# A change to a kernel

A Trainium2 kernel in raw Bass. Each change is traced through the code before it is run; then its result is given, and at the end why.

## The inputs

From the reference program:

~~~python
kernel_name = 'mk_perceiver_d2_seqx_r4_350da2'
~~~

The reference program's inputs, by name, type and shape:

~~~text
x: float32 [16, 64, 256]
ctx_1024: float32 [16, 1601, 256]
L0_xattn_wq: float32 [256, 256]
L0_xattn_bq: float32 [256]
L0_xattn_wk: float32 [256, 256]
L0_xattn_bk: float32 [256]
L0_xattn_wv: float32 [256, 256]
L0_xattn_bv: float32 [256]
L0_xattn_wo: float32 [256, 256]
L0_xattn_bo: float32 [256]
L0_attn_context: float32 [2, 512, 192]
L0_attn_Wq: float32 [256, 1024]
L0_attn_Wk: float32 [192, 1024]
L0_attn_Wv: float32 [192, 1024]
L0_attn_Wout: float32 [1024, 256]
L0_attn_bout: float32 [256]
L0_ffn_gate_w1: float32 [256, 256]
L0_ffn_gate_b1: float32 [256]
L0_ffn_gate_w2: float32 [8, 256]
L0_ffn_gate_b2: float32 [8]
L0_ffn_W1: float32 [1024, 256]
L0_ffn_b1: float32 [1024]
L0_ffn_W2: float32 [256, 1024]
L0_ffn_b2: float32 [256]
L0_ffn_TW1: float32 [8, 1024, 256]
L0_ffn_Tb1: float32 [8, 1024]
L0_ffn_TW2: float32 [8, 256, 1024]
L0_ffn_Tb2: float32 [8, 256]
L1_xattn_Wq: float32 [256, 256]
L1_xattn_bq: float32 [256]
L1_xattn_Wk: float32 [16, 256]
L1_xattn_bk: float32 [16]
L1_xattn_Wv: float32 [16, 256]
L1_xattn_bv: float32 [16]
L1_xattn_Wo: float32 [256, 256]
L1_xattn_bo: float32 [256]
L1_attn_Wq: float32 [256, 256]
L1_attn_bq: float32 [256]
L1_attn_Wk: float32 [256, 256]
L1_attn_bk: float32 [256]
L1_attn_Wv: float32 [256, 256]
L1_attn_bv: float32 [256]
L1_attn_Wo: float32 [256, 256]
L1_attn_bo: float32 [256]
L1_attn_slopes: float32 [16]
L1_ffn_ln1_w: float32 [256]
L1_ffn_ln2_w: float32 [256]
L1_ffn_Wq: float32 [256, 256]
L1_ffn_Wk: float32 [256, 64]
L1_ffn_Wv: float32 [256, 64]
L1_ffn_Wo: float32 [256, 256]
L1_ffn_Wr: float32 [256, 8]
L1_ffn_Wg: float32 [8, 256, 512]
L1_ffn_Wu: float32 [8, 256, 512]
L1_ffn_Wd: float32 [8, 512, 256]
~~~

## The kernel

This version passes the check below. Parts that the changes do not touch are left out, as marked.

~~~python
from contextlib import ExitStack, contextmanager
import numpy as np
import concourse.bass as bass
from concourse import mybir
F32 = mybir.dt.float32
I32 = mybir.dt.int32
ALU = mybir.AluOpType
ACT = mybir.ActivationFunctionType
AX = mybir.AxisListType.X
P = 128
BATCH, SEQ, DIM = 16, 64, 256
TOKENS = BATCH * SEQ
TILES = TOKENS // P
CHUNKS = DIM // P
BANK = 512
HALVES = TOKENS // BANK
HEADS, HEAD_DIM = 16, 16
PAIRS = HEADS // 2
GROUP_PAIRS = 4
GROUPS = 2
GROUP_HEADS = 8
KEYS = 1601
# ... lines 23 to 27 left out
class Core:
# ... lines 29 to 44 left out
    def banks(self, stack, name, n):
        return stack.enter_context(self.nc.psum_tensor(name, [P, n, BANK], F32))
    def sem(self, stack, name):
        semaphore = stack.enter_context(self.nc.semaphore(name))
        self.counted.append(semaphore.num)
        return semaphore
# ... lines 51 to 60 left out
def norm_block(core, name, src, dst, dst_t, centered, feature_scale=None):
    nc = core.nc
    with ExitStack() as stack:
# ... lines 64 to 75 left out
        with core.block() as block:
# ... lines 77 to 119 left out
            def _(act):
                act.wait_ge(spread_ready, 1)
                nc.scalar.activation(spread[:, 1], spread[:, 0], ACT.Sqrt).then_inc(root_ready, 1)
                for half in range(HALVES if dst_t is not None else 0):
                    act.wait_ge(turned_ready, half + 1)
                    for c in range(CHUNKS):
                        scale = 1.0 if feature_scale is None else feature_scale[:, c:c + 1]
                        nc.scalar.activation(dst_t[:, c, half * BANK:(half + 1) * BANK],
                                             turned[:, HALVES * c + half, :], ACT.Copy if feature_scale is None else ACT.Identity,
                                             scale=scale)
def dense_block(core, name, tasks, copies=()):
    nc = core.nc
    units = 4
    with ExitStack() as stack:
        psum = core.banks(stack, f"{name}_psum", 2 * units)
# ... lines 135 to 140 left out
        with core.block() as block:
# ... lines 142 to 148 left out
            def _(pe):
                for i, (products, _, on) in enumerate(tasks):
                    if i >= units:
                        pe.wait_ge(moved[tasks[i - units][2]], moved_count(i - units))
                    u = 2 * (i % units)
# ... lines 154 to 157 left out
            def _(dve):
# ... lines 159 to 163 left out
                for i, (_, move, on) in enumerate(tasks):
                    if on == "dve":
                        dve.wait_ge(products_ready, i + 1)
                        move(psum[:, 2 * (i % units):2 * (i % units) + 2, :], step).then_inc(moved["dve"], 1)
            @block.scalar
            def _(act):
                for i, (_, move, on) in enumerate(tasks):
                    if on == "act":
                        act.wait_ge(products_ready, i + 1)
                        move(psum[:, 2 * (i % units):2 * (i % units) + 2, :], None).then_inc(moved["act"], 1)
def feature_products(weights, m, src_t, chunks=CHUNKS, rows=P, cols=P):
    return [(lambda u, h=h: u[0:cols, h, :], weights[:, k, m * cols:(m + 1) * cols],
             src_t[:, k, h * BANK:(h + 1) * BANK], k == 0, k == chunks - 1)
            for h in range(HALVES) for k in range(chunks)]
def project_feature_major(core, name, jobs):
    nc = core.nc
    tasks = []
    for weights, m_tiles, src_t, dst, bias, relu in jobs:
        for m in range(m_tiles):
            def move_dve(unit, step, m=m, dst=dst, bias=bias, relu=relu):
                out = dst[:, m, :].rearrange("p (h n) -> p h n", h=HALVES)
                if bias is None:
                    return nc.vector.tensor_copy(out, unit)
                if relu:
                    return nc.vector.tensor_scalar(out, unit, bias[:, m:m + 1], 0.0, ALU.add, ALU.max)
                return nc.vector.tensor_scalar(out, unit, bias[:, m:m + 1], None, ALU.add)
            def move_act(unit, step, m=m, dst=dst, bias=bias, relu=relu):
                out = dst[:, m, :].rearrange("p (h n) -> p h n", h=HALVES)
                func = ACT.Relu if relu else (ACT.Copy if bias is None else ACT.Identity)
                return nc.scalar.activation(out, unit, func, bias=0.0 if bias is None else bias[:, m:m + 1])
            on = ("dve", "act")[len(tasks) % 2]
            tasks.append((feature_products(weights, m, src_t), move_dve if on == "dve" else move_act, on))
    dense_block(core, name, tasks)
def add_projection(core, name, heads_t, chunks, weights, x):
    nc = core.nc
    tasks = []
    for t in range(TILES):
        products = [(lambda u: u[:, 0, 0:DIM], heads_t[:, k, t * P:(t + 1) * P], weights[:, k, :],
                     k == 0, k == chunks - 1) for k in range(chunks)]
        def move(unit, step, t=t):
            return nc.vector.tensor_tensor(x[:, t, :], unit[:, 0, 0:DIM], x[:, t, :], ALU.add)
        tasks.append((products, move, "dve"))
    dense_block(core, name, tasks)
A_COLS = 2 * BANK
K_STARTS = list(range(0, KEYS, BANK))
EVEN_KEYS = KEYS + KEYS % 2
# ... lines 210 to 212 left out
def cross_attention(core):
    nc, dram, x = core.nc, core.dram, core.x
    scratch = nc.dram_tensor("q0_scratch", [2, GROUPS, P, TOKENS], F32, kind="Internal").ap()
    layer = "L0_xattn"
    with ExitStack() as outer:
# ... lines 218 to 221 left out
        bk, bv = sb(outer, "bk", [P, GROUPS]), sb(outer, "bv", [P, GROUPS])
        heads_t = sb(outer, "heads_t", [P, GROUPS, TOKENS])
        with ExitStack() as inner:
            wq, bq, bo = sb(inner, "wq", [P, CHUNKS, DIM]), sb(inner, "bq", [P, GROUPS]), sb(inner, "bo", [P, DIM])
            xn, xn_t = sb(inner, "xn", [P, TILES, DIM]), sb(inner, "xn_t", [P, CHUNKS, TOKENS])
            q_t = sb(inner, "q_t", [P, GROUPS, TOKENS])
            parts = [sb(inner, f"q_part{i}", [P, GROUPS, TOKENS], F32R) for i in range(2)]
# ... lines 229 to 232 left out
                   (w_shared[:], dram["L1_xattn_wkv"]), (b_shared[:], dram["L1_xattn_bkv"])])
            norm_block(core, f"{layer}_norm", x, xn, xn_t, True)
            project_feature_major(core, f"{layer}_q", [(wq, GROUPS, xn_t, q_t, bq, False)])
            split_queries_block(core, layer, inner, q_t, parts, scratch, bo)
        cross_attention_block(core, layer, wk, wv, bk, bv, w_shared, b_shared, scratch, heads_t)
        add_projection(core, f"{layer}_out", heads_t, CHUNKS, wo, x)
def split_queries_block(core, name, stack, q_t, parts, scratch, bo):
    nc, x = core.nc, core.x
    high_done = core.sem(stack, f"{name}_high_done")
    low_done = core.sem(stack, f"{name}_low_done")
    scratch_stored = core.sem(stack, f"{name}_scratch_stored")
    with core.block() as block:
        @block.vector
        def _(dve):
            nc.vector.tensor_copy(parts[0][:], q_t[:]).then_inc(high_done, 1)
            dve.wait_ge(high_done, 1)
            nc.vector.tensor_tensor(parts[1][:], q_t[:], parts[0][:].bitcast(F32), ALU.subtract).then_inc(low_done, 1)
        @block.gpsimd
        def _(pool):
            nc.gpsimd.tensor_tensor(x[:], x[:], bo[:].unsqueeze(1).to_broadcast([P, TILES, DIM]), ALU.add)
        @block.sync
        def _(sp):
            for i, done in enumerate((high_done, low_done)):
                sp.wait_ge(done, 1)
                sp.dma_start(scratch[i].rearrange("c p n -> p c n"), parts[i][:].bitcast(F32)).then_inc(scratch_stored, 16)
            sp.wait_ge(scratch_stored, 32)
# ... lines 259 to 275 stand in the diff
        def sem(name):
            return core.sem(stack, f"{layer}_{name}")
        ctx = [sb(f"ctx{i}", [P, CHUNKS, EVEN_KEYS]) for i in range(2)]
        k_part = [sb(f"k_part{i}", [P, GROUPS, EVEN_KEYS], F32R) for i in range(2)]
        k_stack = sb("k_stack", [P, PAIRS, EVEN_KEYS], F32R)
        q_stack = [sb(f"q_stack{i}", [P, PAIRS, 2, SEQ], F32R) for i in range(2)]
        v = [sb(f"v{i}", [P, KEY_TILES, DIM]) for i in range(2)]
        probs = [sb(f"probs{i}", [P, KEYS_PADDED]) for i in range(2)]
        probs_t = sb("probs_t", [P, KEY_TILES, GROUP_PAIRS * P])
        maxima = [sb(f"maxima{i}", [P, 4]) for i in range(2)]
        sums = [sb(f"sums{i}", [P, GROUP_PAIRS, 2]) for i in range(2)]
        totals = sb("totals", [P, 2, GROUP_PAIRS])
        pair_mask = sb("pair_mask", [P, PAIR_ROWS])
        fold = sb("fold", [P, SEQ])
        row_scale = sb("row_scale", [P, GROUP_PAIRS, PAIR_ROWS])
        mixed = sb("mixed", [P, 2, SEQ])
        shared_full = sb("shared_full", [P, BANK])
        v_shared = [sb(f"v_shared{i}", [P, KEY_TILES, HEAD_DIM]) for i in range(2)]
        shared_part = [sb(f"shared_part{i}", [P, BANK], F32R) for i in range(2)]
        scores = core.banks(stack, f"{layer}_scores", 4)
        turned = core.banks(stack, f"{layer}_turned", 2)
        projected = core.banks(stack, f"{layer}_projected", 1)
        weighed = core.banks(stack, f"{layer}_weighed", 1)
        scores_flat = scores[:].rearrange("p b n -> p (b n)")
        turned_tiles = turned[:].rearrange("p b (t n) -> p (b t) n", n=P)
        ctx_loaded = [sem(f"ctx_loaded{i}") for i in range(2)]
        q_loaded = [sem(f"q_loaded{i}") for i in range(2)]
        k_stacked = [sem(f"k_stacked{n}") for n in range(PAIRS)]
        zeros_ready = sem("zeros_ready")
        pads_zeroed = sem("pads_zeroed")
        projection_done = sem("projection_done")
        projection_moved = sem("projection_moved")
        shared_rounded = sem("shared_rounded")
        shared_split = sem("shared_split")
        shared_stored = sem("shared_stored")
        values_stored = [sem(f"values_stored{i}") for i in range(2)]
        keys_rounded = sem("keys_rounded")
        keys_split = sem("keys_split")
        scored = sem("scored")
        halves_maxed = sem("halves_maxed")
        bias_ready = sem("bias_ready")
        exps_done = sem("exps_done")
        mask_zeroed = sem("mask_zeroed")
        mask_ready = sem("mask_ready")
        fold_ready = sem("fold_ready")
        sums_added = sem("sums_added")
        sums_inverted = sem("sums_inverted")
        row_scale_ready = sem("row_scale_ready")
        turned_ready = sem("turned_ready")
        turned_moved = sem("turned_moved")
        weighed_ready = sem("weighed_ready")
        mixed_ready = sem("mixed_ready")
        heads_ready = sem("heads_ready")
        def over_batches(body):
            for b in range(BATCH):
                body(b, b % 2, b == 0, b == BATCH - 1)
        with core.block() as block:
            @block.sync
            def _(sp):
# ... lines 335 to 348 left out
                def store_shared(b):
                    sp.wait_ge(shared_split, b + 1)
                    for i in range(2):
                        for c in range(CHUNKS_PER_GROUP):
                            sp.dma_start(core.k1_scratch[b, i, :, c, :],
                                         shared_part[i][PAIR_ROWS * c:PAIR_ROWS * c + HEAD_DIM, :].bitcast(F32)).then_inc(shared_stored, 16)
                def store_values(b, parity):
                    sp.wait_ge(projection_moved, U * (b + 1))
                    sp.dma_start(core.v1_scratch[b], v_shared[parity][:].rearrange("p t d -> p (t d)")).then_inc(values_stored[parity], 16)
                def batch(b, parity, ctx_left, q_left):
                    for n in range(PAIRS):
                        if n % GROUP_PAIRS == 0:
                            sp.wait_ge(keys_split, K_UNITS * (b + 1) + CHUNKS_PER_GROUP * (n // GROUP_PAIRS + 1))
# ... lines 362 to 367 left out
                    if ctx_left:
                        sp.wait_ge(projection_done, U * (b + 2))
# ... lines 370 to 374 left out
                load_q(0, 0)
                load_q(1, 1)
                for n in range(PAIRS):
                    if n % GROUP_PAIRS == 0:
                        sp.wait_ge(keys_split, CHUNKS_PER_GROUP * (n // GROUP_PAIRS + 1))
                    stack_keys(n)
                store_shared(0)
                sp.wait_ge(projection_done, U)
                load_ctx(2, 0)
                store_values(0, 0)
                for b in range(BATCH - 1):
                    batch(b, b % 2, b < BATCH - 3, b < BATCH - 2)
                sp.wait_ge(shared_stored, 2 * CHUNKS_PER_GROUP * 16 * BATCH)
                for i in range(2):
                    sp.wait_ge(values_stored[i], 8 * BATCH)
            @block.gpsimd
            def _(pool):
                for i in range(2):
                    nc.gpsimd.memset(q_stack[i][:].bitcast(F32), 0.0).then_inc(zeros_ready, 1)
                for i in range(2):
                    nc.gpsimd.memset(probs[i][:, KEYS:KEYS_PADDED], 0.0).then_inc(pads_zeroed, 1)
                for i in range(2):
                    nc.gpsimd.memset(v_shared[i][:, KEY_TILES - 1, :], 0.0).then_inc(mask_ready, 1)
                nc.gpsimd.memset(pair_mask[:], 0.0).then_inc(mask_zeroed, 1)
                pool.wait_ge(mask_zeroed, 1)
# ... lines 400 to 407 stand in the diff
                            pool.wait_ge(k_stacked[n], 64 * b)
                    nc.gpsimd.tensor_copy(k_part[0][:, g, s:s + w], k_part[1][:, g, s:s + w].bitcast(F32)).then_inc(keys_rounded, 1)
                    pool.wait_ge(keys_rounded, K_UNITS * b + u + 1)
                    nc.gpsimd.tensor_tensor(k_part[1][:, g, s:s + w], k_part[1][:, g, s:s + w].bitcast(F32),
                                            k_part[0][:, g, s:s + w].bitcast(F32), ALU.subtract).then_inc(keys_split, 1)
                def split_shared(b):
                    pool.wait_ge(projection_moved, U * b + units.index(("shared", 0)) + 1)
                    if b > 0:
                        pool.wait_ge(shared_stored, 2 * CHUNKS_PER_GROUP * 16 * b)
                    nc.gpsimd.tensor_copy(shared_part[0][:], shared_full[:]).then_inc(shared_rounded, 1)
                    pool.wait_ge(shared_rounded, b + 1)
                    nc.gpsimd.tensor_tensor(shared_part[1][:], shared_full[:], shared_part[0][:].bitcast(F32),
                                            ALU.subtract).then_inc(shared_split, 1)
                def batch(b):
                    for what, i in units:
                        if what == "keys":
                            split_keys(b, i)
                        if what == "shared":
                            split_shared(b)
                for b in range(BATCH):
                    batch(b)
            @block.tensor
            def _(pe):
                def project(b, parity, u):
                    if u == 0:
                        pe.wait_ge(ctx_loaded[parity], 8 * (b - parity) + 16)
                    if not (b == 0 and u == 0):
# ... lines 435 to 442 stand in the diff
                    if what == "values":
                        for i, t in enumerate(v_units[n]):
                            rows = P if t < KEY_TILES - 1 else LAST_KEYS
                            for k in range(CHUNKS):
                                last = nc.tensor.matmul(
                                    projected[0:rows, 0, i * DIM:(i + 1) * DIM],
                                    ctx[parity][:, k, t * P:t * P + rows], wv[:, k, :],
                                    start=k == 0, stop=k == CHUNKS - 1)
                    if what == "shared":
                        for k in range(CHUNKS):
                            for c, s in enumerate(K_STARTS):
                                w = min(BANK, EVEN_KEYS - s)
                                last = nc.tensor.matmul(
                                    projected[PAIR_ROWS * c:PAIR_ROWS * (c + 1), 0, 0:w], w_shared[:, k, :], ctx[parity][:, k, s:s + w],
                                    start=k == 0, stop=k == CHUNKS - 1, skip_group_check=True)
                    if what == "turn":
                        for j in range(BANK // P):
                            last = nc.tensor.transpose(projected[:, 0, j * P:(j + 1) * P], shared_full[:, j * P:(j + 1) * P], core.ident[:])
                    last.then_inc(projection_done, 1)
                def score(b, parity, n, half):
                    pair = PAIRS * b + n
                    if half == 0:
                        pe.wait_ge(k_stacked[n], 64 * b + 64)
                    if not (isinstance(b, int) and pair == 0):
                        pe.wait_ge(exps_done, 2 * pair - 1 + half)
                    for s in K_STARTS[2 * half:2 * half + 2]:
                        w = min(BANK, EVEN_KEYS - s)
                        last = nc.tensor.matmul(scores[:, s // BANK, 0:w], q_stack[parity][:, n].rearrange("p h q -> p (h q)"),
                                                k_stack[:, n, s:s + w], start=True, stop=True)
                    last.then_inc(scored, 1)
                def turn(b, n, part):
                    pair = PAIRS * b + n
                    pe.wait_ge(exps_done, 2 * pair + part + 1)
                    if not (isinstance(b, int) and pair == 0 and part == 0):
                        pe.wait_ge(turned_moved, 2 * pair + part)
                    tiles = range(0, 8) if part == 0 else range(8, KEY_TILES)
                    for i, t in enumerate(tiles):
                        last = nc.tensor.transpose(turned_tiles[:, i, :], probs[n % 2][:, t * P:(t + 1) * P], core.ident[:])
# ... lines 481 to 486 stand in the diff
                    for t in range(KEY_TILES):
                        rows = P if t < KEY_TILES - 1 else LAST_KEYS
                        for p in range(GROUP_PAIRS):
                            c = PAIR_ROWS * (GROUP_PAIRS * g + p)
                            last = nc.tensor.matmul(
                                weighed[32 * p:32 * (p + 1), 0, 0:P], v[parity][0:rows, t, c:c + 32],
                                probs_t[0:rows, t, p * P:(p + 1) * P],
                                start=t == 0, stop=t == KEY_TILES - 1, skip_group_check=True)
                    pe.wait_ge(row_scale_ready, group + 1)
                    for p in range(GROUP_PAIRS):
                        last = nc.tensor.matmul(weighed[32 * p:32 * (p + 1), 0, P:P + SEQ], row_scale[:, p, :], fold[:],
                                                start=True, stop=True, skip_group_check=True)
                    last.then_inc(weighed_ready, 1)
                def batch(b, parity, first, last):
# ... lines 501 to 511 stand in the diff
                            weigh(b, parity, 0)
                        if n > 0:
                            turn(b, n - 1, 0)
                        elif not first:
# ... lines 516 to 527 stand in the diff
                over_batches(batch)
                turn(BATCH - 1, PAIRS - 1, 0)
                turn(BATCH - 1, PAIRS - 1, 1)
                weigh(BATCH - 1, 1, 1)
            @block.vector
            def _(dve):
                def move_projection(b, parity, u):
# ... lines 535 to 542 stand in the diff
                        ins = nc.vector.tensor_scalar(k_part[1][:, g, s:s + w].bitcast(F32), projected[:, 0, 0:w], bk[:, g:g + 1], None,
                                                      ALU.add)
                    if what == "values":
                        tiles = v_units[n]
                        full = [t for t in tiles if t < KEY_TILES - 1]
                        if full:
                            m = len(full)
                            ins = nc.vector.tensor_copy(v[parity][:, full[0]:full[0] + m, :],
                                                        projected[:, 0, 0:m * DIM].rearrange("p (t c) -> p t c", c=DIM))
                        else:
                            ins = nc.vector.tensor_copy(v[parity][0:LAST_KEYS, KEY_TILES - 1, :],
                                                        projected[0:LAST_KEYS, 0, 0:DIM])
                    if what == "shared":
                        if b > 0:
                            dve.wait_ge(shared_split, b)
                        ins = nc.vector.tensor_scalar(shared_full[:], projected[:, 0, :], b_shared[:], None, ALU.add)
                    if what == "turn":
                        blocks = projected[:, 0, :].rearrange("p (j c e) -> p c j e", j=BANK // P, e=PAIR_ROWS)
                        full = KEY_TILES - 1
                        if b > 1:
                            dve.wait_ge(values_stored[parity], 16 * (b // 2))
                        nc.vector.tensor_copy(v_shared[parity][:, 0:full, :].rearrange("p (c j) e -> p c j e", j=BANK // P),
                                              blocks[:, 0:CHUNKS_PER_GROUP - 1, :, HEAD_DIM:PAIR_ROWS])
                        ins = nc.vector.tensor_copy(v_shared[parity][0:LAST_KEYS, full, :], blocks[0:LAST_KEYS, CHUNKS_PER_GROUP - 1, 0, HEAD_DIM:PAIR_ROWS])
                    ins.then_inc(projection_moved, 1)
                def maximum(b, n, half):
# ... lines 569 to 575 left out
                        dve.wait_ge(halves_maxed, 2 * pair + 2)
                        nc.vector.tensor_scalar(maxima[n % 2][:, 2:3], maxima[n % 2][:, 0:1], maxima[n % 2][:, 1:2],
                                                -SCALE, ALU.max, ALU.mult).then_inc(bias_ready, 1)
                def invert_sums(b, g):
                    group = GROUPS * b + g
                    dve.wait_ge(exps_done, 2 * GROUP_PAIRS * (group + 1))
                    nc.vector.tensor_tensor(totals[:, 0], sums[g][:, :, 0], sums[g][:, :, 1], ALU.add).then_inc(sums_added, 1)
                    dve.wait_ge(sums_added, group + 1)
                    nc.vector.reciprocal(totals[:, 1], totals[:, 0]).then_inc(sums_inverted, 1)
                    dve.wait_ge(sums_inverted, group + 1)
                    nc.vector.tensor_tensor(row_scale[:], pair_mask[:].unsqueeze(1).to_broadcast([P, GROUP_PAIRS, PAIR_ROWS]),
                                            totals[:, 1].unsqueeze(2).to_broadcast([P, GROUP_PAIRS, PAIR_ROWS]),
                                            ALU.mult).then_inc(row_scale_ready, 1)
                def keep_heads(b, g):
                    group = GROUPS * b + g
                    dve.wait_ge(weighed_ready, group + 1)
                    nc.vector.tensor_scalar(mixed[:, 0], weighed[:, 0, 0:SEQ], core.even_head[:], None, ALU.mult).then_inc(mixed_ready, 1)
                    dve.wait_ge(mixed_ready, 3 * group + 1)
                    nc.vector.scalar_tensor_tensor(mixed[:, 1], weighed[:, 0, SEQ:P], core.odd_head[:], mixed[:, 0],
                                                   ALU.mult, ALU.add).then_inc(mixed_ready, 1)
                    dve.wait_ge(mixed_ready, 3 * group + 2)
                    nc.vector.tensor_tensor(mixed[:, 0], mixed[:, 1], weighed[:, 0, P:P + SEQ], ALU.mult).then_inc(mixed_ready, 1)
                    dve.wait_ge(mixed_ready, 3 * group + 3)
                    nc.vector.tensor_scalar(heads_t[:, g, ds(b * SEQ, SEQ)], mixed[:, 0], bv[:, g:g + 1], None,
                                            ALU.add).then_inc(heads_ready, 1)
                def batch(b, parity, first, last):
# ... lines 602 to 617 stand in the diff
                            invert_sums(b - 1, 1)
                dve.wait_ge(mask_ready, 4)
                nc.vector.tensor_tensor(fold[:], core.ident[:, 0:SEQ], core.ident[:, SEQ:P], ALU.add).then_inc(fold_ready, 1)
                for u in range(U):
                    move_projection(0, 0, u)
                over_batches(batch)
                invert_sums(BATCH - 1, 1)
                keep_heads(BATCH - 1, 1)
            @block.scalar
            def _(act):
                def move_turned(b, n, part):
                    pair = PAIRS * b + n
                    act.wait_ge(turned_ready, 2 * pair + part + 1)
                    if n % GROUP_PAIRS == 0 and part == 0 and not (isinstance(b, int) and pair == 0):
                        act.wait_ge(weighed_ready, GROUPS * b + n // GROUP_PAIRS)
                    t, m = (0, 8) if part == 0 else (8, KEY_TILES - 8)
                    p = n % GROUP_PAIRS
                    nc.scalar.activation(probs_t[:, t:t + m, p * P:(p + 1) * P], turned_tiles[:, 0:m, :],
                                         ACT.Copy).then_inc(turned_moved, 1)
                def exps(b, n, half):
                    pair = PAIRS * b + n
                    if half == 0:
                        act.wait_ge(bias_ready, pair + 1)
                        if not (isinstance(b, int) and pair < 2):
                            act.wait_ge(turned_ready, 2 * pair - 2)
                        if n % GROUP_PAIRS == 0 and not (isinstance(b, int) and b == 0):
                            act.wait_ge(sums_added, GROUPS * (b - 1) + n // GROUP_PAIRS + 1)
                    lo, hi = (0, A_COLS) if half == 0 else (A_COLS, KEYS)
                    nc.scalar.activation(probs[n % 2][:, lo:hi], scores_flat[:, lo:hi], ACT.Exp,
# ... lines 647 to 695 left out
def wide_attention_block(core, xn_t, heads_t):
    nc, dram = core.nc, core.dram
    SCALE = 1.5 * float(WIDE_DIM) ** -0.5
    U = 6
    WIDE_GROUPS = TILES // QUERY_TILES
    with ExitStack() as stack:
        def sb(name, shape):
            return core.sbuf(stack, f"wide_{name}", shape)
        def sem(name):
            return core.sem(stack, f"wide_{name}")
# ... lines 706 to 713 left out
        probs_t = [sb(f"probs_t{i}", [P, WIDE_KEY_TILES, BANK]) for i in range(2)]
# ... lines 715 to 717 left out
        projected = core.banks(stack, "wide_projected", 1)
# ... lines 719 to 722 left out
        projection_moved = sem("projection_moved")
# ... lines 724 to 741 left out
        with core.block() as block:
            @block.sync
            def _(sp):
# ... lines 745 to 750 left out
                with sp.Fori(0, WIDE_HEADS // 2 - 1) as j:
                    for parity in range(2):
                        used = sp.snap(U * (2 * j + parity + 1))
# ... lines 754 to 756 left out
            def _(pe):
                def project(h, parity, u):
                    if u == 0:
                        pe.wait_ge(weights_loaded[parity], 24 * (h - parity) + 48)
                    if not (isinstance(h, int) and U * h + u == 0):
                        pe.wait_ge(projection_moved, U * h + u)
                    for k in range(CHUNKS):
                        if u < 2:
                            last = nc.tensor.matmul(projected[:, 0, :], w_q[parity][:, k, :],
                                                    xn_t[:, k, u * BANK:(u + 1) * BANK], start=k == 0, stop=k == 1)
                        elif u < 4:
                            last = nc.tensor.matmul(projected[:, 0, :], w_k[parity][:, k, :],
                                                    ctx[:, k, (u - 2) * BANK:(u - 1) * BANK], start=k == 0, stop=k == 1)
                    if u >= 4:
                        for i in range(4):
                            t = 4 * (u - 4) + i
                            for k in range(CHUNKS):
                                last = nc.tensor.matmul(projected[:, 0, i * P:(i + 1) * P], ctx[:, k, t * P:(t + 1) * P],
                                                        w_v[parity][:, k, :], start=k == 0, stop=k == 1)
                    last.then_inc(projection_done, 1)
                def score(h, parity, t):
# ... lines 778 to 780 left out
                    for s in range(HALVES):
                        last = nc.tensor.matmul(scores[t % 2][:, s, :], q_t[parity][:, t * P:(t + 1) * P],
                                                k_t[parity][:, s * BANK:(s + 1) * BANK], start=True, stop=True)
                    last.then_inc(scored, 1)
                def turn(h, t):
# ... lines 786 to 802 left out
                def head(h, parity, first, last):
                    pe.wait_ge(projection_moved, U * h + U)
                    for t in range(TILES):
# ... lines 806 to 810 left out
                        if not last and 2 <= t:
                            project(h + 1, 1 - parity, t - 2)
                        if t > 0:
                            turn(h, t - 1)
                        elif not first:
                            turn(h - 1, TILES - 1)
                pe.wait_ge(ctx_loaded, 16)
                for u in range(U):
                    project(0, 0, u)
                over_heads(pe, head)
                turn(WIDE_HEADS - 1, TILES - 1)
                weigh(WIDE_HEADS - 1, 1, 1)
            @block.vector
            def _(dve):
                def move_projection(h, parity, u):
                    dve.wait_ge(projection_done, U * h + u + 1)
                    if u < 2:
                        out = q_t[parity][:, u * BANK:(u + 1) * BANK]
                    elif u < 4:
                        out = k_t[parity][:, (u - 2) * BANK:(u - 1) * BANK]
                    else:
                        out = v[parity][:, 4 * (u - 4):4 * (u - 3), :].rearrange("p t d -> p (t d)")
                    nc.vector.tensor_copy(out, projected[:, 0, :]).then_inc(projection_moved, 1)
# ... lines 834 to 850 left out
                def keep_heads(h, g):
                    dve.wait_ge(weighed_ready, WIDE_GROUPS * h + g + 1)
                    nc.vector.tensor_copy(heads_t[:, ds(h, 1), g * BANK:(g + 1) * BANK].rearrange("p o n -> p (o n)"),
                                          weighed[:, 0, :]).then_inc(heads_ready, 1)
                def head(h, parity, first, last):
                    for t in range(TILES):
# ... lines 857 to 862 left out
                        if not last and 2 <= t:
                            move_projection(h + 1, 1 - parity, t - 2)
                for u in range(U):
                    move_projection(0, 0, u)
# ... lines 867 to 918 left out
        def sem(name):
            return core.sem(stack, f"ffn_{name}")
# ... lines 921 to 1123 left out
CHUNKS_OF_KEYS = len(K_STARTS)
# ... lines 1125 to 1172 left out
def shared_attention_block(core, v, bv, scratch, heads_t):
# ... lines 1174 to 1179 left out
    HALF_STARTS = (0, A_COLS, EVEN_KEYS)
    RING_STEPS = {-6: 1, -5: 1, -4: 1, -3: 2, -2: 1, -1: 1, 0: 1, 1: 2, 2: 1, 3: 1, 4: 1, 5: 2, 6: 1}
    assert sum(RING_STEPS.values()) == RING_UNITS
    units_before = {t: sum(n for s, n in RING_STEPS.items() if s < t) for t in RING_STEPS}
    MAXIMA_STEP, FIRST_TURN_STEP, SECOND_TURN_STEP = 7, 2, 4
    with ExitStack() as stack:
        def sb(name, shape, dtype=F32):
            return core.sbuf(stack, f"shared_{name}", shape, dtype)
        def sem(name):
            return core.sem(stack, f"shared_{name}")
        k = [sb(f"k{i}", [P, EVEN_KEYS], F32R) for i in range(BUFFERS)]
# ... lines 1191 to 1228 left out
        with core.block() as block:
            @block.sync
            def _(sp):
                def load(b):
# ... lines 1233 to 1235 left out
                    for r in range(4):
                        sp.dma_start(k[slot][r * HEAD_DIM:(r + 1) * HEAD_DIM].bitcast(F32),
                                     core.k1_scratch[b, r // 2].rearrange("r c n -> r (c n)")[:, 0:EVEN_KEYS]).then_inc(loaded[slot], 16)
# ... lines 1239 to 1268 left out
            def _(pe):
                def fill_ring(b, i):
# ... lines 1271 to 1277 left out
                    for s in K_STARTS[2 * half:2 * half + 2]:
                        w = min(BANK, EVEN_KEYS - s)
                        last = nc.tensor.matmul(ring[:, s // BANK, 0:w],
# ... lines 1281 to 1321 left out
                def batch(b):
                    for t in range(KEY_TILES):
                        score(b, t)
                        for unit in ring_steps(b, t):
                            fill_ring(*unit)
# ... lines 1327 to 1340 left out
                for unit in early_units:
                    fill_ring(*unit)
# ... lines 1343 to 1349 left out
            def _(dve):
# ... lines 1351 to 1398 left out
                for unit in early_units:
                    take_maximum(*unit)
# ... lines 1401 to 1406 left out
            def _(act):
# ... lines 1408 to 1412 left out
                def batch(b):
                    for t in range(KEY_TILES):
# ... lines 1415 to 1418 left out
                        for h in range(2):
                            act.wait_ge(scored, 2 * n + h + 1)
                            nc.scalar.activation(exps[n % 2][0:m, h * BANK:(h + 1) * BANK], scores[0:m, h, :],
# ... lines 1422 to 1427 left out
def value_tasks(nc, xn_t, wv, v):
    tasks = []
    per_unit = 4
    for b0 in range(0, BATCH, per_unit):
# ... lines 1432 to 1434 left out
        def move(unit, step, b0=b0):
            return nc.scalar.activation(v[:, b0:b0 + per_unit, :, 0:HEAD_DIM].rearrange("p b n d -> p (b n) d"),
                                        unit[:, 0, :].rearrange("p (n d) -> p n d", d=HEAD_DIM), ACT.Copy)
        tasks.append((products, move, "act"))
# ... lines 1439 to 1442 left out
def self_attention_block(core, name, q_t, v, bias, bv, heads_t, fills=()):
# ... lines 1444 to 1449 left out
    with ExitStack() as stack:
        def sb(n, shape):
            return core.sbuf(stack, f"{name}_{n}", shape)
        def sem(n):
            return core.sem(stack, f"{name}_{n}")
# ... lines 1455 to 1477 left out
        with core.block() as block:
# ... lines 1479 to 1485 left out
            def _(pe):
                def score(u):
                    if u >= 2:
                        pe.wait_ge(logits_ready, u - 1)
                    for g in range(GROUPS):
# ... lines 1491 to 1497 left out
                def turn(u):
# ... lines 1499 to 1528 left out
                for u in range(UNITS):
                    if u > 0:
                        weigh(u - 1)
                    turn(u)
# ... lines 1533 to 1635 left out
def rotary_tasks(core, name, stack, xn_t, weights, swapped, cos, sin, dst):
    nc = core.nc
    parts = [[core.sbuf(stack, f"{name}_part_{n}{i}", [P, BANK // SEQ, SEQ]) for n in ("cos", "sin")] for i in range(2)]
    tasks = []
    for m in range(CHUNKS):
        for h in range(HALVES):
            products = [(lambda u, i=i: u[:, i, :], w[:, k, m * P:(m + 1) * P], xn_t[:, k, h * BANK:(h + 1) * BANK],
                         k == 0, k == CHUNKS - 1) for i, w in enumerate((weights, swapped)) for k in range(CHUNKS)]
            def move(unit, step, m=m, h=h):
                views = [unit[:, i, :].rearrange("p (b s) -> p b s", s=SEQ) for i in range(2)]
                shape = [P, BANK // SEQ, SEQ]
# ... lines 1647 to 1649 left out
                last = nc.vector.tensor_tensor(dst[:, m, h * BANK:(h + 1) * BANK].rearrange("p (b s) -> p b s", s=SEQ),
                                               part_cos[:], part_sin[:], ALU.add)
                return last
            tasks.append((products, move, "dve"))
# ... lines 1654 to 1686 left out
def moe_experts(core):
    nc, dram, h, hn, hn_t = core.nc, core.dram, core.h, core.hn, core.hn_t
    with ExitStack() as stack:
# ... lines 1690 to 1692 left out
        slots = core.sbuf(stack, "moe_slots", [P, 2, TILES], I32)
# ... lines 1694 to 1697 left out
        router_block(core, hn_t, core.router, core.order, ratios, slots, tile_expert)
        experts_block(core, w_in, w_out, weights_loaded, ratios, slots, tile_expert)
# ... lines 1700 to 1710 left out
def router_block(core, hn_t, router, order, ratios, slots, tile_expert):
    nc = core.nc
    shape = [P, TILES, EXPERTS]
    with ExitStack() as stack:
# ... lines 1715 to 1723 left out
        psum = core.banks(stack, "router_psum", 2)
# ... lines 1725 to 1737 left out
        with core.block() as block:
# ... lines 1739 to 1758 left out
            def _(dve):
# ... lines 1760 to 1801 left out
                nc.vector.tensor_copy(slots[:], place[:])
# ... lines 1803 to 1808 left out
def experts_block(core, w_in, w_out, weights_loaded, ratios, slots, tile_expert):
    nc, x, h, hn = core.nc, core.x, core.h, core.hn
    IN_BUFFERS, OUT_BUFFERS = 4, 3
    with ExitStack() as stack:
        def sb(name, shape):
            return core.sbuf(stack, f"experts_{name}", shape)
        def sem(name):
            return core.sem(stack, f"experts_{name}")
# ... lines 1817 to 1843 left out
        with core.block() as block:
            @block.gpsimd
            def _(pool):
                for t in range(TILES):
                    for choice in range(2):
                        nc.gpsimd.indirect_dma_start(core.slot_in, bass.IndirectOffsetOnAxis(ap=slots[:, choice, t:t + 1], axis=0),
# ... lines 1850 to 1852 left out
                for t in range(TILES):
                    for choice in range(2):
                        nc.gpsimd.indirect_dma_start(found[:, choice, t, :], None, core.slot_out,
                                                     bass.IndirectOffsetOnAxis(ap=slots[:, choice, t:t + 1], axis=0)
# ... lines 1857 to 1983 left out
def perceiver(nc, dram, out):
    core = Core(nc, dram)
    with ExitStack() as stack:
# ... lines 1987 to 1991 left out
        core.k1_scratch = nc.dram_tensor("k1_scratch", [BATCH, 2, HEAD_DIM, len(K_STARTS), BANK], F32, kind="Internal").ap()
# ... lines 1993 to 2004 left out
        with ExitStack() as late:
            core.k_blocks = core.sbuf(late, "k_blocks", [P, GROUPS, GROUP_HEADS, TOKENS])
# ... lines 2007 to 2027 left out
def layouts(i):
# ... lines 2029 to 2036 left out
    d = {
        "x": i["x"].reshape(TILES, P, DIM).transpose(1, 0, 2),
        "ctx_t": np.concatenate([i["ctx_1024"], i["ctx_1024"][:, -1:]], 1)[:, :EVEN_KEYS].transpose(0, 2, 1).reshape(
            BATCH, CHUNKS, P, EVEN_KEYS).transpose(0, 2, 1, 3),
# ... lines 2041 to 2121 left out
~~~

## The check

Each version is built for the chip and then run in the instruction-level simulator with its race detector on. The run must end, and the outputs must be finite and agree with the reference within bounds. A version can fail by a data race, a semaphore race, a deadlock, NaN or inf, wrong values, a read of memory that it has not written, or a refusal by the build. The simulator fills memory that was never written with NaN and refuses most reads of bytes that still belong to an earlier tile.

## Change 1, to the kernel above

~~~diff
--- before.py
+++ after.py
@@ -259,17 +259,16 @@
 def cross_attention_block(core, layer, wk, wv, bk, bv, w_shared, b_shared, scratch, heads_t):
     nc, dram = core.nc, core.dram
     SCALE = float(HEAD_DIM) ** -0.5
-    k_units = [(g, s) for g in range(GROUPS) for s in K_STARTS]
+    CHUNKS_PER_GROUP = len(K_STARTS)
+    cuts = [EVEN_KEYS * i // (2 * CHUNKS_PER_GROUP) * 2 for i in range(CHUNKS_PER_GROUP + 1)]
+    k_units = [(g, s, e - s) for g in range(GROUPS) for s, e in zip(cuts, cuts[1:])]
     v_units = [list(range(t, min(t + 2, KEY_TILES))) for t in range(0, KEY_TILES, 2)]
     K_UNITS = len(k_units)
-    CHUNKS_PER_GROUP = len(K_STARTS)
     V_UNITS = len(v_units)
-    units = ([("keys", i) for i in range(CHUNKS_PER_GROUP)] + [("shared", 0)]
-             + [("keys", i) for i in range(CHUNKS_PER_GROUP, K_UNITS)] + [("values", i) for i in range(V_UNITS)] + [("turn", 0)])
+    odd_units = [("shared", 0)] + [("values", i) for i in range(V_UNITS)]
+    units = [unit for i in range(K_UNITS) for unit in (("keys", i), odd_units[i])] + [("turn", 0)]
     U = len(units)
-    slots = [[i] for i in range(CHUNKS_PER_GROUP)] + [[i] for i in range(CHUNKS_PER_GROUP + 1, U)]
-    slots[CHUNKS_PER_GROUP - 1].append(CHUNKS_PER_GROUP)
-    assert len(slots) == 2 * PAIRS
+    assert U == 2 * PAIRS + 1
     with ExitStack() as stack:
         def sb(name, shape, dtype=F32):
             return core.sbuf(stack, f"{layer}_{name}", shape, dtype)
@@ -400,8 +399,7 @@
                 for e in range(2):
                     nc.gpsimd.memset(pair_mask[e * SEQ:(e + 1) * SEQ, e * HEAD_DIM:(e + 1) * HEAD_DIM], 1.0).then_inc(mask_ready, 1)
                 def split_keys(b, u):
-                    g, s = k_units[u]
-                    w = min(BANK, EVEN_KEYS - s)
+                    g, s, w = k_units[u]
                     pool.wait_ge(projection_moved, U * b + units.index(("keys", u)) + 1)
                     if s == 0 and not (isinstance(b, int) and b == 0):
                         for n in range(GROUP_PAIRS * g, GROUP_PAIRS * (g + 1)):
@@ -435,8 +433,7 @@
                         pe.wait_ge(projection_moved, U * b + u)
                     what, n = units[u]
                     if what == "keys":
-                        g, s = k_units[n]
-                        w = min(BANK, EVEN_KEYS - s)
+                        g, s, w = k_units[n]
                         for k in range(CHUNKS):
                             last = nc.tensor.matmul(projected[:, 0, 0:w], wk[:, k, g * P:(g + 1) * P],
                                                     ctx[parity][:, k, s:s + w], start=k == 0, stop=k == CHUNKS - 1)
@@ -481,6 +478,8 @@
                     last.then_inc(turned_ready, 1)
                 def weigh(b, parity, g):
                     group = GROUPS * b + g
+                    if g == 0:
+                        pe.wait_ge(projection_moved, U * (b + 1))
                     pe.wait_ge(turned_moved, 2 * GROUP_PAIRS * (group + 1))
                     if not (isinstance(b, int) and group == 0):
                         pe.wait_ge(heads_ready, group)
@@ -501,11 +500,9 @@
                     for n in range(PAIRS):
                         if n == 0:
                             pe.wait_ge(q_loaded[parity], 64 * (b - parity) + 128)
-                            pe.wait_ge(projection_moved, U * (b + 1))
                         score(b, parity, n, 0)
                         if not last:
-                            for u in slots[2 * n]:
-                                project(b + 1, 1 - parity, u)
+                            project(b + 1, 1 - parity, 2 * n)
                         if n == 1 and not first:
                             weigh(b - 1, 1 - parity, 1)
                         if n == GROUP_PAIRS + 1:
@@ -516,12 +513,13 @@
                             turn(b - 1, PAIRS - 1, 0)
                         score(b, parity, n, 1)
                         if not last:
-                            for u in slots[2 * n + 1]:
-                                project(b + 1, 1 - parity, u)
+                            project(b + 1, 1 - parity, 2 * n + 1)
                         if n > 0:
                             turn(b, n - 1, 1)
                         elif not first:
                             turn(b - 1, PAIRS - 1, 1)
+                        if n == PAIRS - 1 and not last:
+                            project(b + 1, 1 - parity, U - 1)
                 for u in range(U):
                     project(0, 0, u)
                 pe.wait_ge(fold_ready, 1)
@@ -535,8 +533,7 @@
                     dve.wait_ge(projection_done, U * b + u + 1)
                     what, n = units[u]
                     if what == "keys":
-                        g, s = k_units[n]
-                        w = min(BANK, EVEN_KEYS - s)
+                        g, s, w = k_units[n]
                         if s == 0 and b > 0:
                             for pair in range(GROUP_PAIRS * g, GROUP_PAIRS * (g + 1)):
                                 dve.wait_ge(k_stacked[pair], 64 * b)
@@ -602,16 +599,16 @@
                     for n in range(PAIRS):
                         maximum(b, n, 0)
                         if not last:
-                            for u in slots[2 * n]:
-                                move_projection(b + 1, 1 - parity, u)
+                            move_projection(b + 1, 1 - parity, 2 * n)
                         maximum(b, n, 1)
                         if n == 1 and not first:
                             keep_heads(b - 1, 1)
                         if n == GROUP_PAIRS + 1:
                             keep_heads(b, 0)
                         if not last:
-                            for u in slots[2 * n + 1]:
-                                move_projection(b + 1, 1 - parity, u)
+                            move_projection(b + 1, 1 - parity, 2 * n + 1)
+                        if n == PAIRS - 1 and not last:
+                            move_projection(b + 1, 1 - parity, U - 1)
                         if n == GROUP_PAIRS:
                             invert_sums(b, 0)
                         if n == 0 and not first:
~~~

### Trace

1. The diff, hunk by hunk.
 - Unit table: `cuts` replaces `K_STARTS` for key units, `k_units` gains a width, `units` interleaves keys with `odd_units`, and `slots` goes. This sets `U`, the use of the `projected` bank, and every `projection_*` count.
 - Pool `split_keys`, PE `project` and DVE `move_projection`: `w` comes from the tuple. They touch `k_part`, `projected` and `ctx`.
 - PE `weigh`: new `projection_moved >= U * (b + 1)` when g == 0.
 - PE `batch`: the same wait is removed at n == 0. Units 2n and 2n+1 are issued directly, and unit U-1 follows at n == 7.
 - DVE `batch`: the same renumbering of moves.

2. Numbers. `EVEN_KEYS` is 1602 and `K_STARTS` is 0, 512, 1024, 1536, so `CHUNKS_PER_GROUP` is 4. The cuts are 0, 1602//8*2 = 400, 3204//8*2 = 800, 4806//8*2 = 1200, 6408//8*2 = 1602. The widths are 400, 400, 400 and 402, all even and within 512. 1601 keys make 13 tiles (`KEY_TILES`, whose own line is left out), so there are 7 value units and `odd_units` has 8 entries. `units` has 16 + 1 = 17 entries, and `assert U == 2 * PAIRS + 1` holds. The order is keys0, shared, keys1, values0, ..., keys7, values6, turn.

3. Do key units still cover each group? Four per group tile 0..1602, the first with s == 0, so the `s == 0` waits on `k_stacked` still stand before a group's first write. `keys_split` still gains 4 per group, which `CHUNKS_PER_GROUP * (n // GROUP_PAIRS + 1)` expects. Covered.

4. Does the removed n == 0 wait expose `k_stack`? `score` keeps `pe.wait_ge(k_stacked[n], 64 * b + 64)`, and the SP stacks only after `keys_split`. The other user was `v`: `weigh(b, parity, 0)` now waits for 17(b+1) itself, and g == 1 comes later on the same PE queue. `projected` is guarded inside `project` by `projection_moved, U * b + u`. Each consumer has a wait.

5. `v[1 - parity]` is now written early. At batch b, values0 of b+1 is unit 3, at n == 1 half 1. `weigh(b - 1, 1 - parity, 1)`, which reads the same buffer, is issued at n == 1 before it. On the DVE, `keep_heads(b - 1, 1)` precedes `move_projection(..., 3)` and waits `weighed_ready`, 2(b-1)+1+1 = 2b. The Trainium skill's TensorE page also says matmuls complete in program order, so unit 3's `projection_done` follows the weigh. Ordered.

6. Can the new interleave deadlock? At n == 7 the PE runs score half 0, project 14, turn, score half 1, project 15, turn, project 16. The DVE runs maximum, move 14, maximum, move 15, move 16. Each project waits only for the move before it, and each move for its own project. Pool's `split_shared(b)` needs `shared_stored` 128·b, from stores of batches up to b-1. The printed `store_shared` waits `shared_split`, which Pool issues in batch b-1. Its call site inside SP `batch` is in left-out lines, but nothing printed makes it depend on later Pool work. No cycle appears.

7. `shared_full` reuse. The turn unit (16) reads it on PE. The next write is unit 1 of the next batch, behind `projection_done >= U * b + 2`, hence after the transposes. Pool's read is covered by `dve.wait_ge(shared_split, b)`. Safe.

8. The shared unit follows keys0 now. What does its move read? The write is `projected[PAIR_ROWS * c:PAIR_ROWS * (c + 1), 0, 0:w]` with `w = min(BANK, EVEN_KEYS - s)`. With 32-row blocks, c = 0, 1, 2 write 512 columns on partitions 0-95. c = 3 has s = 1536 and w = 66, so partitions 96-127 get columns 0-65 only. The move is `nc.vector.tensor_scalar(shared_full[:], projected[:, 0, :], b_shared[:], None, ALU.add)`, which reads all 512 columns on 128 partitions. Columns 66-511 of partitions 96-127 come from whatever an earlier unit left.

9. Who left them before? In the passing order keys0 to keys3 came first, and keys0 wrote `projected[:, 0, 0:512]` on all 128 partitions. The remainder was stale but finite. The skill's PSUM page says the start flag clears bits, not data, so that stale data stayed readable.

10. Who leaves them now, in batch 0? The prologue runs `project(0, 0, 0)`: keys0, w = 400, writing columns 0-399 on all partitions. Then `project(0, 0, 1)` is shared. Columns 400-511 on partitions 96-127 have had no write in this tensor: 32 × 112 words. `move_projection(0, 0, 1)` reads them right after `projection_done >= 2`. No memset of `projected` appears; Pool cannot reach PSUM, and the printed DVE code ahead of the move only builds `fold` and moves keys0 to `k_part`.

11. Could an earlier block's use of the bank fill them? `projected` follows 4 score banks and 2 turned banks. If banks are handed out in order it is the seventh. The query projection has two tasks, units 0 and 1, filling banks 0-3 of its eight; the norm's printed indices also reach only four. Nothing printed writes the seventh. If some earlier tensor had, those bytes would still be its contents, and such a read is also refused.

12. Does the bad region matter downstream? It goes into `shared_full`, then the split and the store. The load of `k1_scratch` takes `[:, 0:EVEN_KEYS]`, which drops it for keys. The turn unit transposes columns 384-511 including the bad rows. Whether NaN spreads across rows there need not be settled, since the DVE read comes first.

13. Later batches: values units write 512 columns over 128 partitions, so the leftover is finite from batch 1 on. Only the first trip is bad, on every schedule.

14. Forecast. The ordering, counts and moved waits hold. The narrowed keys0 no longer initialises the columns that the full-bank read in the first shared move needs, so an unwritten PSUM read is expected first. NaN is how it could otherwise be reported.

Verdict before the run: it reads memory that it has not written, or goes out of bounds (chance of passing: 6 in 100).

### Result

The version read memory that it had not written, or went out of bounds.

~~~text
RuntimeError: Attempt to read data for psum tensor L0_xattn_projected (id: 5) accessed memory that's partially uninitialized
~~~

## Trying a fix

Steps 8 to 10 found this fault. The message names `L0_xattn_projected`: `projected[:, 0, :]` in the first shared move reads columns 400-511 of partitions 96-127, unwritten in batch 0. A zero fill before unit 1's `projection_done` supplies them and keeps the balanced cuts and interleaving.

~~~diff
--- before.py
+++ after.py
@@ -535,4 +535,6 @@
                     if what == "keys":
                         g, s, w = k_units[n]
+                        if b == 0 and n == 0:
+                            nc.vector.memset(projected[PAIR_ROWS * (CHUNKS_PER_GROUP - 1):P, 0, w:BANK], 0.0)
                         if s == 0 and b > 0:
                             for pair in range(GROUP_PAIRS * g, GROUP_PAIRS * (g + 1)):
~~~

The fill follows `projection_done >= 1` and precedes the first key move, whose `projection_moved` releases the shared matmuls. Those signal `projection_done` 2, so the full-bank read comes after the fill. It covers exactly columns 400-511 on partitions 96-127 and changes no count. Later batches inherit finite full-bank transposes. The risks are completion order of two DVE instructions, already relied on in the turn move, and a second fault in left-out SP lines. Chance of passing: 86 in 100.

The patched version passed the check.

The run confirms that filling columns 400-511 of partitions 96-127 ends the refused read, and that the left-out SP lines hid no second fault under this check. The patched version was not run on a chip. The patch cures the fault, adds no wait and gives up no part of the change. The memset has no increment of its own: it relies on the later key move's `projection_moved` covering it, as the turn move's first copy already does.

## Why change 1 failed

The deciding rule, that a read of PSUM words never written is refused, comes from the check and the message. Before the change, keys0 was 512 wide and ran before shared, so it had written every column that block 3's matmul skips.

On a chip (not run) PSUM keeps old data, so the Trainium skill's PSUM page implies a stale read, not an error. The key load drops these columns and the turn move skips their transposed rows, so finite leftovers do no harm. Whether a stale NaN would spread through the transpose is not settled.

The trace in hindsight. The forecast was right, and by the real cause; steps 8 to 10 decide it. Step 13 is false in "values units write 512 columns over 128 partitions": values6 holds only tile 12, so it writes 256 columns and `LAST_KEYS` rows. Its conclusion survives, because the turn unit after it writes all four 128-column blocks. Step 11 guesses the bank order, and step 6 leans on a `store_shared` call site that is left out. Step 6 is also incomplete in "each move for its own project": move 16 waits `values_stored[parity]` as well, for the store of two batches earlier; its conclusion survives, since the patched version keeps that wait and ends. The result settles step 11's doubt: nothing earlier had made those words readable. The patched version keeps the cuts, interleave and moved waits, which bears out the conclusions of steps 3 to 7 for the simulator only.

To carry over. When units sharing a PSUM bank are narrowed or reordered, list for each full-bank read which earlier write on the first trip covers every partition and column; a wider neighbour may have been initialising the part that the unit's own matmuls skip.
